# A change to a kernel

A Trainium2 kernel in raw Bass. Each change is traced through the code before it is run; then its result is given, and at the end why.

## The reference

~~~python
import numpy as np
import jax
import jax.numpy as jnp
def _softmax(x, axis=-1):
    return jax.nn.softmax(x, axis=axis)
def _gelu(x):
    return jax.nn.gelu(x, approximate=True)
def _silu(x):
    return jax.nn.silu(x)
def _sigmoid(x):
    return jax.nn.sigmoid(x)
def _layernorm(x, axis=-1, eps=1e-05):
    m = jnp.mean(x, axis=axis, keepdims=True)
    v = jnp.var(x, axis=axis, keepdims=True)
    return (x - m) / jnp.sqrt(v + eps)
def _scatter_add(tgt, idx, src, axis=0):
    return tgt.at[idx].add(src)
def _segment_sum(src, seg, n):
    return jax.ops.segment_sum(src, seg, n)
kernel_name = 'mk_xattn_ffn_d1_seqx_r4_8e1ab7'
def setup_inputs(seed: int=0):
    np.random.seed(seed)
    _w = jnp.asarray
    def _rec_inputs():
        import jax
        import jax.numpy as jnp
        _rk = jax.random.key(seed)
        x = 4.136e-05 + 0.9999 * jax.random.normal(jax.random.fold_in(_rk, 1), (64, 256, 256), jnp.float32)
        _lenS = 256 - jax.random.randint(jax.random.fold_in(_rk, 7), (64,), 0, max(1, 256 // 4) + 1, jnp.int32)
        _lenS2 = 120 - jax.random.randint(jax.random.fold_in(_rk, 8), (64,), 0, max(1, 120 // 4) + 1, jnp.int32)
        _ctx_1024P = jax.random.normal(jax.random.fold_in(_rk, 11), (64, 16, 256), jnp.float32)
        _ctx_1024c = jax.random.dirichlet(jax.random.fold_in(_rk, 511), 0.3 * jnp.ones((16,), jnp.float32), (64, 120))
        _ctx_1024t = jnp.einsum('bsk,bkd->bsd', _ctx_1024c, _ctx_1024P)
        _ctx_1024t = _ctx_1024t * jax.lax.rsqrt(jnp.mean(jnp.square(_ctx_1024t)) + 1e-12) * 0.953939
        ctx_1024 = 7.22013e-05 + 1.00017 * (_ctx_1024t + 0.3 * jax.random.normal(jax.random.fold_in(_rk, 611), (64, 120, 256), jnp.float32))
        return (x, ctx_1024)
    x, ctx_1024 = _rec_inputs()
    def _L0_xattn_setup():
        import jax, jax.numpy as jnp
        import numpy as np
        D_MODEL = 256
        N_HEADS = 16
        D_HEAD = D_MODEL // N_HEADS
        LN_EPS = 1e-05
        def layer_norm(x, gamma, beta):
            mu = jnp.mean(x, axis=-1, keepdims=True)
            var = jnp.mean(jnp.square(x - mu), axis=-1, keepdims=True)
            return (x - mu) * jax.lax.rsqrt(var + LN_EPS) * gamma + beta
        key = jax.random.key(seed)
        ks = jax.random.split(key, 8)
        B, T = (4, 512)
        s = 1.0 / np.sqrt(D_MODEL)
        return {'encoder_seq': jax.random.normal(ks[0], (B, T, D_MODEL), jnp.float32), 'decoder_seq': jax.random.normal(ks[1], (B, T, D_MODEL), jnp.float32), 'Wq': jax.random.normal(ks[2], (D_MODEL, D_MODEL), jnp.float32) * s, 'bq': jnp.zeros((D_MODEL,), jnp.float32), 'Wk': jax.random.normal(ks[3], (D_MODEL, D_MODEL), jnp.float32) * s, 'bk': jnp.zeros((D_MODEL,), jnp.float32), 'Wv': jax.random.normal(ks[4], (D_MODEL, D_MODEL), jnp.float32) * s, 'bv': jnp.zeros((D_MODEL,), jnp.float32), 'ln_gamma': jnp.ones((D_MODEL,), jnp.float32), 'ln_beta': jnp.zeros((D_MODEL,), jnp.float32)}
    _L0_xattn_all = _L0_xattn_setup()
    _L0_xattn_in = {k: v for k, v in _L0_xattn_all.items() if k in ('Wq', 'bq', 'Wk', 'bk', 'Wv', 'bv', 'ln_gamma', 'ln_beta')}
    del _L0_xattn_all
    def _L0_ffn_setup():
        import jax, jax.numpy as jnp
        import numpy as np
        B, S, H, E = (2, 512, 256, 16)
        key = jax.random.key(seed)
        k0, k1, k2, k3 = jax.random.split(key, 4)
        tokens = jax.random.normal(k0, (B, S, H), dtype=jnp.float32)
        gate_w = jax.random.normal(k1, (E, H), dtype=jnp.float32) * H ** (-0.5)
        expert_w = jax.random.normal(k2, (E, H, H), dtype=jnp.float32) * H ** (-0.5)
        expert_b = jax.random.normal(k3, (E, H), dtype=jnp.float32) * 0.01
        return {'tokens': tokens, 'gate_w': gate_w, 'expert_w': expert_w, 'expert_b': expert_b}
    _L0_ffn_all = _L0_ffn_setup()
    _L0_ffn_in = {k: v for k, v in _L0_ffn_all.items() if k in ('gate_w', 'expert_w', 'expert_b')}
    del _L0_ffn_all
    return {'x': x, 'ctx_1024': ctx_1024, 'L0_xattn_Wq': _L0_xattn_in['Wq'], 'L0_xattn_bq': _L0_xattn_in['bq'], 'L0_xattn_Wk': _L0_xattn_in['Wk'], 'L0_xattn_bk': _L0_xattn_in['bk'], 'L0_xattn_Wv': _L0_xattn_in['Wv'], 'L0_xattn_bv': _L0_xattn_in['bv'], 'L0_xattn_ln_gamma': _L0_xattn_in['ln_gamma'], 'L0_xattn_ln_beta': _L0_xattn_in['ln_beta'], 'L0_ffn_gate_w': _L0_ffn_in['gate_w'], 'L0_ffn_expert_w': _L0_ffn_in['expert_w'], 'L0_ffn_expert_b': _L0_ffn_in['expert_b']}
def reference(x, ctx_1024, L0_xattn_Wq, L0_xattn_bq, L0_xattn_Wk, L0_xattn_bk, L0_xattn_Wv, L0_xattn_bv, L0_xattn_ln_gamma, L0_xattn_ln_beta, L0_ffn_gate_w, L0_ffn_expert_w, L0_ffn_expert_b):
    import jax
    import jax.numpy as jnp
    def _L0_xattn_ref(encoder_seq, decoder_seq, Wq, bq, Wk, bk, Wv, bv, ln_gamma, ln_beta):
        import jax, jax.numpy as jnp
        import numpy as np
        D_MODEL = 256
        N_HEADS = 16
        D_HEAD = D_MODEL // N_HEADS
        LN_EPS = 1e-05
        def layer_norm(x, gamma, beta):
            mu = jnp.mean(x, axis=-1, keepdims=True)
            var = jnp.mean(jnp.square(x - mu), axis=-1, keepdims=True)
            return (x - mu) * jax.lax.rsqrt(var + LN_EPS) * gamma + beta
        B, T_dec, _ = decoder_seq.shape
        T_enc = encoder_seq.shape[1]
        q = (decoder_seq @ Wq.T + bq).reshape(B, T_dec, N_HEADS, D_HEAD)
        k = (encoder_seq @ Wk.T + bk).reshape(B, T_enc, N_HEADS, D_HEAD)
        v = (encoder_seq @ Wv.T + bv).reshape(B, T_enc, N_HEADS, D_HEAD)
        scale = 1.0 / np.sqrt(D_HEAD)
        kv = jnp.einsum('bthd,bthe->bhde', k, v)
        att = jnp.einsum('bqhd,bhde->bqhe', q, kv) * scale
        att = att.reshape(B, T_dec, D_MODEL)
        return layer_norm(att + decoder_seq, ln_gamma, ln_beta)
    def _L0_ffn_ref(tokens, gate_w, expert_w, expert_b):
        import jax, jax.numpy as jnp
        import numpy as np
        B, S, H, E = (2, 512, 256, 16)
        b, s, h = tokens.shape
        logits = jnp.einsum('bsh,eh->bse', tokens, gate_w)
        weights = jax.nn.softmax(logits, axis=-1)
        top2_w, top2_idx = jax.lax.top_k(weights, 2)
        flat = tokens.reshape(b * s, h)
        flat_w = top2_w.reshape(b * s, 2)
        flat_idx = top2_idx.reshape(b * s, 2)
        y = jax.nn.relu(jnp.einsum('nh,edh->ned', flat, expert_w) + expert_b[None, :, :])
        sel = jnp.take_along_axis(y, flat_idx[:, :, None], axis=1)
        out = jnp.sum(sel * flat_w[:, :, None], axis=1)
        return out.reshape(b, s, h)
    x = x + _L0_xattn_ref(ctx_1024, _layernorm(x, axis=-1), L0_xattn_Wq, L0_xattn_bq, L0_xattn_Wk, L0_xattn_bk, L0_xattn_Wv, L0_xattn_bv, L0_xattn_ln_gamma, L0_xattn_ln_beta)
    x = x + _L0_ffn_ref(_layernorm(x, axis=-1), L0_ffn_gate_w, L0_ffn_expert_w, L0_ffn_expert_b)
    return x
_drawn_inputs = setup_inputs
def setup_inputs(seed=0):
    import zlib
    import numpy as np
    out = dict(_drawn_inputs(seed))
    spreads = {'L0_xattn_bq': (0.0, 0.1),
     'L0_xattn_bk': (0.0, 0.1),
     'L0_xattn_bv': (0.0, 0.1),
     'L0_xattn_ln_gamma': (1.0, 0.2),
     'L0_xattn_ln_beta': (0.0, 0.1)}
    factors = {'L0_ffn_expert_b': 38.448}
    for name, (base, spread) in spreads.items():
        noise = np.random.default_rng([zlib.crc32(name.encode()), seed]).standard_normal(out[name].shape)
        drawn = base * np.exp(spread * noise) if base else spread * noise
        out[name] = jnp.asarray(drawn.astype(out[name].dtype))
    for name, factor in factors.items():
        out[name] = (out[name] * factor).astype(out[name].dtype)
    return out
~~~

## The kernel

This version passes the check below. Parts that the changes do not touch are left out, as marked.

~~~python
from contextlib import ExitStack
import concourse.bass as bass
from concourse import mybir
F32 = mybir.dt.float32
F32R = mybir.dt.float32r
BF16 = mybir.dt.bfloat16
I32 = mybir.dt.int32
U32 = mybir.dt.uint32
ALU = mybir.AluOpType
ACT = mybir.ActivationFunctionType
AX_X = mybir.AxisListType.X
P = 128
NB, S, D = 64, 256, 256
# ... lines 14 to 22 left out
ROW = D + 8
FULL = D + ROW
BINS = E // 2
REGION = TOK + P
MIDDLES = BINS * REGION
TILES = TOK // P + BINS
# ... lines 29 to 31 left out
OUT_ROWS = TOK + TILES * P
DUMP = TILES * P
BUMP = DUMP + 2 * E * P
LEAD, FILLS = 12, 34
V = 24
PAIRS = V // 2
FILL = TILES // FILLS
WHOLE_PAIRS = TOK // P // 2
TRIPS = (WHOLE_PAIRS + BINS) // PAIRS
MIXED = PAIRS - BINS
WARM_START, WARM_ATTEND, WARM_H2, WARM_GATE, WARM_TABLE, WARM_LOADS, WARM_BOUNDARY, WARM_ROWS = 12, 7, 4, 6, 21, 18, 18, 4
WARM_AFTER = 8
WE_PIECES = 8
ROW_CHUNKS = E * D // P
SLABS = 8
GROUP, GROUPS = 2, E // 2
SUM_STEP = SLABS + 2
FIRST_FOLD, FOLD_STEPS = SUM_STEP + 2, 3
FIRST_HEAD = FIRST_FOLD + FOLD_STEPS
PART_LAG = 3
SINGLE_PAIRS = 2
RB = 4
LOG_EXP_SET = 6
class Batch:
    def __init__(self, c):
        self.c = c
    def __sub__(self, n):
        return Batch(self.c - n)
    def __add__(self, n):
        return Batch(self.c + n)
    def exists(self):
        return 0 <= self.c < NB
    def times(self, k, plus=0):
        return k * self.c + plus
    def uses(self, bufs, k):
        return k * (self.c // bufs + 1)
    def buf(self, bufs):
        return self.c % bufs
def settle(eng, passed):
# ... lines 71 to 74 left out
def expert_bodies(eng, body, k, peel_first=0, peel_last=0):
    for i in range(peel_first):
        body(k, i)
    with eng.Fori(peel_first, TRIPS - peel_last) as i:
        body(k, i)
    for i in range(TRIPS - peel_last, TRIPS):
        body(k, i)
def pair_number(k, i, j):
    return i * PAIRS + (k * TRIPS * PAIRS + j)
def mixed_pair(i, j):
    return isinstance(i, int) and i == TRIPS - 1 and MIXED <= j < PAIRS
def rows_loaded(k, i, j):
    n = j % PAIRS
    each_pass = 32 * TRIPS - 16 * (n >= MIXED)
    return i * 32 + (32 * (j // PAIRS) + 32 - 16 * mixed_pair(i, j) + k * each_pass - 16 * (k + 1) * (n < SINGLE_PAIRS))
def put_count(k, i, j):
    n = j % PAIRS
    each_pass = 32 * TRIPS - 16 * (n >= MIXED - 1)
    return i * 32 + (32 * (j // PAIRS) + k * each_pass)
def first_trip(i):
    return isinstance(i, int) and i == 0
def table_reader(nc, eng, table, column, max_val):
    regs = [eng.alloc_register(f"column{column}_{n}") for n in range(V)]
    def read(k, i):
        count = min(P - i * V, V) if isinstance(i, int) else V
# ... lines 100 to 103 left out
def build(nc, x, ctx_t, wkv_t, wq_t, gate_t, we_t, we_slabs, bkv, be, bq, gamma, beta, out):
    bins = [nc.dram_tensor("bins0", [ROWS, ROW], F32, kind="Internal").ap(),
            nc.dram_tensor("bins1", [BUMP + TILES * P, FULL], F32, kind="Internal").ap()]
    be_dram = nc.dram_tensor("be_dram", [E * D], F32, kind="Internal").ap()
    with ExitStack() as ctx:
# ... lines 109 to 112 left out
        def sem(name):
            return ctx.enter_context(nc.semaphore(name))
# ... lines 115 to 118 left out
        before = sb("before", [P, P], BF16)
# ... lines 120 to 136 left out
        be_in = sb("be_in", [P, ROW_CHUNKS])
        w_sums = sb("w_sums", [P, ROW_CHUNKS])
        be_less = sb("be_less", [P, 2, ROW_CHUNKS])
# ... lines 140 to 142 left out
        zeros = sb("zeros", [P, 2 * D])
# ... lines 144 to 201 left out
        row_in = sb("row_in", [P, V, FULL])
# ... lines 203 to 242 left out
        s_wsum = sem("weight_row_sums_ready")
        s_less = sem("bias_less_sums_step")
# ... lines 245 to 247 left out
        s_be_in = sem("expert_bias_loaded")
# ... lines 249 to 308 left out
        s_in = [sem(f"row_pair_loaded{n}") for n in range(PAIRS)]
        s_even_in = [sem(f"even_row_tile{n}_loaded") for n in range(SINGLE_PAIRS)]
        s_even_prt = sem("even_row_tile_transposed")
        s_even_rhead = sem("even_row_tile_head_ready")
        s_even_rt = sem("even_row_tile_copied")
        s_even_py = sem("even_tile_multiplied")
        s_even_y = sem("even_tile_result_ready")
        s_loc0 = sem("first_second_position_step")
        s_even_sum = sem("even_tile_rows_summed")
        s_mixed = sem("mixed_tiles_found")
        s_weights = sem("mixed_weights_ready")
        s_mixed_loc = sem("mixed_second_position_step")
        s_half = sem("mixed_half_summed")
        s_prt = sem("row_pair_transposed")
        s_rhead = sem("row_heads_ready")
        s_rt = sem("row_pair_copied")
        s_py = sem("pair_multiplied")
        s_y = sem("pair_result_ready")
        s_loc = sem("second_position_step")
        s_part = [sem(f"partial_sums_loaded{n}") for n in range(PAIRS)]
        s_sum2 = sem("pair_rows_summed")
        s_put = [sem(f"pair_rows_put{n}") for n in range(PAIRS)]
        x_v = x.rearrange("(n p t) d -> n p t d", p=P, t=NT)
        def batch_of(view, b):
            return view[b.c]
        def pieces(step, each):
            return range(max(0, min(step * each, WE_PIECES)), max(0, min((step + 1) * each, WE_PIECES)))
        def piece(n):
            return slice(n * E * D // WE_PIECES, (n + 1) * E * D // WE_PIECES)
        def expert(e):
            return slice(e * D, (e + 1) * D)
        def group(g):
            return slice(g * GROUP * D, (g + 1) * GROUP * D)
        block = ctx.enter_context(nc.Block())
        @block.sync
        def _(sp):
            def load(b):
                n = b.buf(4)
                if b.c >= 4:
# ... lines 348 to 363 left out
            sp.dma_start(be_in[:], be.rearrange("(p n) -> p n", p=P)).then_inc(s_be_in, 16)
# ... lines 365 to 367 left out
            def prepare_experts(step):
                if step == SUM_STEP + 1:
                    sp.wait_ge(s_less, 2)
                    sp.dma_start(be_dram.rearrange("(p m) -> p m", p=P), be_less[:, 1]).then_inc(s_ebd, 16)
                for n in pieces(step - 4, 1):
                    sp.dma_start(we[:, :, piece(n)],
                                 we_t.rearrange("(c p) n -> p c n", p=P)[:, :, piece(n)]
                                 ).then_inc(s_we[n // (WE_PIECES // 2)], 16)
                if step in (LEAD - 4, LEAD - 3):
                    q = step - (LEAD - 4)
                    spare = bins[0][SPARE + 4 * q * P:SPARE + 4 * (q + 1) * P, :].rearrange("(j p) d -> p j d", p=P)
                    sp.dma_start(spare[:, :, 0:D], zeros[:, 0:D].unsqueeze(1).to_broadcast([P, 4, D])
                                 ).then_inc(s_init, 16)
                    sp.dma_start(spare[:, :, D:ROW], pad_facts[:, 1, 4 * q:4 * q + 4, :]).then_inc(s_init, 16)
                if step == 0:
                    sp.wait_ge(s_const, 2)
                    ends = bins[0][REGION:REGION + MIDDLES, :].rearrange("(r n) d -> n r d", n=REGION)[0:P]
                    sp.dma_start(ends[:, :, 0:D], zeros[:, 0:D].unsqueeze(1).to_broadcast([P, BINS, D])
                                 ).then_inc(s_init, 16)
                    sp.dma_start(ends[:, :, D:ROW], pad_facts[:, 0, BINS:2 * BINS, :]).then_inc(s_init, 16)
            def fill_second(n):
                rows1 = bins[1][n * FILL * P:(n + 1) * FILL * P, :].rearrange("(n p) d -> p n d", p=P)
                sp.dma_start(rows1[:, :, 0:2 * D], zeros[:].unsqueeze(1).to_broadcast([P, FILL, 2 * D])
                             ).then_inc(s_prefill, 16)
                sp.dma_start(rows1[:, :, 2 * D:FULL], tile_facts[:, n * FILL:(n + 1) * FILL, :]
                             ).then_inc(s_prefill, 16)
            def step(s):
                nxt = s + 4
                if nxt.exists():
                    load(nxt)
                if s.c < LEAD:
                    prepare_experts(s.c)
                if LEAD <= s.c < LEAD + FILLS:
                    fill_second(s.c - LEAD)
            dense_steps(step, 0, NB)
            for n in range(4):
                sp.wait_ge(s_row[n], 32 * (NB // 4))
            sp.wait_ge(s_init, 2 * 16 * 3)
            sp.wait_ge(s_prefill, 2 * 16 * FILLS)
            sp.wait_ge(s_table, 1)
            first_rows = table_reader(nc, sp, table, 0, [ROWS - P, DUMP - P])
# ... lines 409 to 413 left out
            def rows_of(k, i):
                firsts = first_rows(k, i)
                if isinstance(i, int) and i == TRIPS - 1:
                    firsts = firsts + [f for m in mixed_rows(k) for f in (m, None)]
                return firsts
            def load_first(k, i):
                firsts = rows_of(k, i)
                for j in range(1 if first_trip(i) else 0, PAIRS):
                    if not first_trip(i):
                        sp.wait_ge(s_put[j], put_count(k, i, j))
                    for t in range(1 if mixed_pair(i, j) else 2):
                        sp.dma_start(row_in[:, 2 * j + t, D:FULL], bins[k][bass.ds(firsts[2 * j + t], P), :]
                                     ).then_inc(s_even_in[j] if first_trip(i) and j < SINGLE_PAIRS and t == 0 else s_in[j],
                                                16)
            def load_second(k, i):
                firsts = rows_of(k, i)
                def load_part(j, low, high, landed):
                    for t in range(2 * j, 2 * j + (1 if mixed_pair(i, j) else 2)):
                        first = first_trip(i) and t == 2 * j and j < SINGLE_PAIRS and landed is s_in[j]
                        sp.dma_start(row_in[:, t, low:high], bins[k][bass.ds(firsts[t], P), low:high]
                                     ).then_inc(s_even_in[j] if first else landed, 16)
                if first_trip(i):
                    for j in range(PAIRS):
                        sp.wait_ge(s_put[j], put_count(1, 0, j))
                    for j in range(PART_LAG):
                        load_part(j, D, FULL, s_in[j])
                    load_part(0, 0, D, s_part[0])
                    for j in range(PART_LAG, PAIRS):
                        load_part(j, D, FULL, s_in[j])
                        load_part(j - PART_LAG + 1, 0, D, s_part[j - PART_LAG + 1])
                    for j in range(PAIRS - PART_LAG + 1, PAIRS):
                        load_part(j, 0, D, s_part[j])
                else:
                    for j in range(PAIRS):
                        sp.wait_ge(s_sum2, pair_number(k, i, j) - PAIRS + 1)
                        load_part(j, 0, FULL, s_in[j])
            expert_bodies(sp, load_first, 0, peel_first=1, peel_last=1)
            expert_bodies(sp, load_second, 1, peel_first=1, peel_last=1)
            for j in range(PAIRS):
                sp.wait_ge(s_put[j], put_count(2, 0, j))
        @block.gpsimd
        def _(pool):
            steps = [0]
            def done(ins):
                steps[0] += 1
                ins.then_inc(s_step, 1)
                pool.wait_ge(s_step, steps[0])
            done(pool.memset(ident[:], 0.0))
            pool.affine_select(out=ident[:], in_=ident[:], compare_op=ALU.not_equal, fill=1.0, base=0,
                               pattern=[[-1, P]], channel_multiplier=1).then_inc(s_ident, 1)
# ... lines 464 to 470 left out
            def context_rest(b):
# ... lines 472 to 474 left out
                pool.tensor_tensor(c_rest[:, b.buf(2)], c_sb[:, b.buf(4)],
                                   c_head[:, b.buf(2)].bitcast(F32),
                                   ALU.subtract).then_inc(s_crest, 1)
# ... lines 478 to 511 left out
            pool.iota(ids, [[S, 4], [1, NT]], base=0, channel_multiplier=NT).then_inc(s_const, 1)
            pool.wait_ge(s_beta, 16)
            def make_pads():
                pool.wait_ge(s_const, 1)
                done(pool.memset(zeros[:], 0.0))
                done(pool.memset(pad_facts[:], 0.0))
                done(pool.memset(pad_facts[:, :, :, E1_COL - D], -1.0))
                number = pad_facts[:].bitcast(I32)
                done(pool.iota(number[:, :, :, RANK_COL - D], [[E * P, 2], [P, E]], base=DUMP, channel_multiplier=1))
                done(pool.memset(tile_facts, 0.0))
                pool.iota(tile_facts.bitcast(I32)[:, :, ID_COL - D], [[P, TILES]], base=PAD_ID,
                          channel_multiplier=1).then_inc(s_const, 1)
            def add_slab(n):
                if n == 1:
                    pool.wait_ge(s_slab0, 16)
                else:
                    pool.wait_ge(s_slab, 16 * (n - 1))
                pool.dma_start(slab_sum.rearrange("p m j -> p (m j)"), we_slabs[n], accum_op=ALU.add
                               ).then_inc(s_slab, 16)
            def add_bias(g):
                if g == 0:
                    pool.wait_ge(s_ebd, 16)
                pool.wait_ge(s_we[g // (GROUPS // 2)], 16 * WE_PIECES // 2)
                if g >= 2:
                    pool.wait_ge(s_fold[g % 2], 16 * (g // 2))
                pool.dma_start(we[:, :, group(g)],
                               be_dram[group(g)].partition_broadcast(P).unsqueeze(1).to_broadcast([P, KC, GROUP * D]),
                               accum_op=ALU.add).then_inc(s_fold[g % 2], 16)
            def subtract_heads(g):
                pool.wait_ge(s_wminus, GROUP * (g + 1))
                pool.dma_start(we[:, :, group(g)], we_minus, accum_op=ALU.add).then_inc(s_wrest, 16)
            def step(s):
                p = s - 1
                if p.exists():
                    pool.wait_ge(s_x1, p.times(NT, NT))
                if (s + 1).exists():
                    context_rest(s + 1)
                if s.exists():
                    n = s.buf(2)
                    pool.wait_ge(s_x[s.buf(4)], s.uses(4, 16))
                    pool.tensor_tensor(x_beta[:, n], x_sb[:, s.buf(4)],
                                       beta_sb[:].unsqueeze(1).to_broadcast([P, NT, D]),
# ... lines 554 to 557 left out
                if f.exists():
# ... lines 559 to 565 left out
                    if f.c < NB - 1:
                        pool.wait_ge(s_w0, f.times(1, 1))
                        pool.tensor_tensor(r[:, :, W1_COL], r[:, :, W0_COL], exps[:, :, E + 1], ALU.mult).then_inc(s_w1, 1)
                    if f.c >= 4:
                        pool.wait_ge(s_id, (f - 4).times(1, 1))
                    pool.wait_ge(s_w1, f.times(1, 1))
                    pool.wait_ge(s_e1, f.times(1, 1))
                    pool.wait_ge(s_pos, f.times(1, 1))
                    if f.c == 0:
                        pool.wait_ge(s_init, 32)
                    for t in range(NT):
                        pool.indirect_dma_start(
                            out=bins[0], in_=r[:, t, :],
                            out_offset=bass.IndirectOffsetOnAxis(
                                ap=r[:, t, POS_COL:POS_COL + 1].bitcast(I32), axis=0),
                            in_offset=None).then_inc(s_row[f.buf(4)], 16)
                if 0 <= s.c < SLABS - 1:
                    add_slab(s.c + 1)
                g, n = divmod(s.c - FIRST_FOLD, FOLD_STEPS)
                if 0 <= g < GROUPS and n == 0:
                    add_bias(g)
                for g in range(GROUPS):
                    if s.c == FIRST_HEAD + 2 * GROUP * (g + 1):
                        subtract_heads(g)
            dense_steps(step, 0, NB + 3)
            pool.wait_ge(s_prefill, 2 * 16 * FILLS)
            def put(k, i):
                for j in range(PAIRS):
                    single = first_trip(i) and j < SINGLE_PAIRS
                    if not single:
                        pool.wait_ge(s_sum2, pair_number(k, i, j) + 1)
                        settle(pool, s_passed)
                    last = isinstance(i, int) and i == TRIPS - 1
                    for t in range(2 * j, 2 * j + (1 if last and j >= MIXED - 1 else 2)):
                        if single and t % 2 == 0:
                            pool.wait_ge(s_even_sum, SINGLE_PAIRS * k + j + 1)
# ... lines 602 to 612 left out
        def _(pe):
# ... lines 614 to 748 left out
            def transpose_tile(j, t, bank):
                for c in range(KC):
                    at = D + c * P
                    mm = pe.transpose(bank[:, t, c, :],
                                      row_in[:, 2 * (j % PAIRS) + t, at:at + P], ident[:])
                return mm
            def transpose_rows(k, i, j):
                pe.wait_ge(s_in[j % PAIRS], rows_loaded(k, i, j))
# ... lines 757 to 763 left out
            def offsets(k, i):
                at = places(k, i)
                if isinstance(i, int) and i == TRIPS - 1:
# ... lines 767 to 789 left out
            def first_tiles(k, at, bank):
# ... lines 791 to 793 left out
                def transpose_odd(j):
                    pe.wait_ge(s_in[j], rows_loaded(k, 0, j))
# ... lines 796 to 815 left out
            def multiply(k, i):
                at = first_at if first_trip(i) else offsets(k, i)
                for j in range(SINGLE_PAIRS if first_trip(i) else 0, PAIRS):
                    ending = isinstance(i, int) and i == TRIPS - 1 and j >= PAIRS - 2
# ... lines 820 to 831 left out
        def _(act):
# ... lines 833 to 940 left out
            for t, landed in enumerate((s_even_in[0], s_in[0])):
                at = nc.snap(first_regs[t], min_val=0, max_val=ROWS - P)
                act.dma_start(row_in[:, t, D:FULL], bins[0][bass.ds(at, P), :]).then_inc(landed, 16)
            def head_rows(k, i, j):
                number = pair_number(k, i, j)
                act.wait_ge(s_prt, number + 1)
                if not (isinstance(number, int) and number < RB):
                    act.wait_ge(s_py, number + 1 - RB)
                tiles = slice(0, 1 if mixed_pair(i, j) else 2)
                act.activation(row_head[:, j % RB, tiles], ps_rt[j % RB][:, tiles], ACT.Copy).then_inc(s_rhead, 1)
            def weigh_tile(k, j, t, bank):
                out_of, w = bank[:, t, :], D + (W0_COL, W1_COL)[k]
                return act.activation(out_of, out_of, ACT.Relu, scale=row_in[:, 2 * (j % PAIRS) + t, w:w + 1])
# ... lines 954 to 990 left out
            def choice(k, i):
                if first_trip(i):
                    first_tiles(k)
                for j in range(4 if first_trip(i) else 0, PAIRS):
                    head_rows(k, i, j)
                    weigh(k, i, j - 2)
            for k in range(2):
                expert_bodies(act, choice, k, peel_first=2, peel_last=1)
                for j in range(PAIRS - 2, PAIRS):
                    weigh(k, TRIPS - 1, j)
        @block.vector
        def _(dve):
# ... lines 1003 to 1007 left out
            def mean_shift(n, b):
                dve.wait_ge(s_rstd[n], b.times(1, 1))
                dve.scalar_tensor_tensor(out=nmr[:], in0=st[:, n, b.buf(2), :, 1], scalar=-1.0,
                                         in1=rstd[:, n, b.buf(2), :], op0=ALU.mult, op1=ALU.mult).then_inc(s_nmr[n], 1)
            def copy_scores(b):
# ... lines 1013 to 1015 left out
                dve.tensor_tensor(scores, logits, rstd[:, 2, b.buf(2), :].unsqueeze(2).to_broadcast([P, NT, E]),
                                  ALU.mult).then_inc(s_sc, 1)
# ... lines 1018 to 1021 left out
            def score_gaps(b):
                dve.wait_ge(s_top, b.times(1, 1))
                dve.tensor_tensor(gaps[:], scores_top[:, :, 0:E + 2], top[:, :, 0:1].to_broadcast([P, NT, E + 2]),
                                  ALU.subtract).then_inc(s_gap, 1)
# ... lines 1026 to 1031 left out
            def mark_experts(b):
                dve.wait_ge(s_topi, b.times(1, 1))
                dve.tensor_tensor(onehot[:, b.buf(2)], iota_e[:].unsqueeze(1).unsqueeze(1).to_broadcast([P, NT, 2, E]),
                                  top_i[:, b.buf(2), :, 0:2].unsqueeze(3).to_broadcast([P, NT, 2, E]),
# ... lines 1036 to 1042 left out
            def first_weights(b):
                dve.wait_ge(s_inv, b.times(1, 1))
                dve.tensor_tensor(rows[:, b.buf(4), :, W0_COL], inverse[:], rstd[:, 2, b.buf(2), :],
                                  ALU.mult).then_inc(s_w0, 1)
            def second_weights(b):
                dve.wait_ge(s_w0, b.times(1, 1))
                r = rows[:, b.buf(4)]
                dve.tensor_tensor(r[:, :, W1_COL], r[:, :, W0_COL], exps[:, :, E + 1], ALU.mult).then_inc(s_w1, 1)
            def pick_ranks(b):
                dve.wait_ge(s_prk, b.times(1, 1))
                dve.tensor_tensor(picked[:], rank.rearrange("p t c e -> p (t c) e"),
                                  onehot[:, b.buf(2)].rearrange("p t c e -> p (t c) e"),
                                  ALU.mult).then_inc(s_pick, 1)
            def place(b):
# ... lines 1057 to 1059 left out
                with nc.allow_low_precision(reason="one whole number of each sum is not zero"):
# ... lines 1061 to 1073 left out
            def mask_ktv(b):
# ... lines 1075 to 1077 left out
                dve.tensor_tensor(kvm[:].rearrange("p c n -> p (c n)"), ktv,
                                  head_mask[:].rearrange("p c n -> p (c n)"), ALU.mult).then_inc(s_m, 1)
            def scale(b):
                dve.wait_ge(s_mv[1], b.times(1, 1))
                for t in range(NT):
                    i = dve.scalar_tensor_tensor(out=scaled[:, t, :], in0=att[:, t, :],
                                                 scalar=st[:, 1, b.buf(2), t, 1:2], in1=gamma_sb[:],
                                                 op0=ALU.subtract, op1=ALU.mult)
                i.then_inc(s_scaled, 1)
            def finish_x1(b):
                dve.wait_ge(s_scaled, b.times(1, 1))
                dve.wait_ge(s_rstd[1], b.times(1, 1))
                dve.wait_ge(s_xb, b.times(1, 1))
                if b.c >= 2:
                    dve.wait_ge(s_h2, (b - 2).times(1, 1))
                for t in range(NT):
                    dve.scalar_tensor_tensor(out=x1[:, b.buf(2), t, :], in0=scaled[:, t, :],
                                             scalar=rstd[:, 1, b.buf(2), t:t + 1],
                                             in1=x_beta[:, b.buf(2), t, :], op0=ALU.mult,
                                             op1=ALU.add).then_inc(s_x1, 1)
            def centre_gate():
                dve.wait_ge(s_gsum, 1)
                dve.scalar_tensor_tensor(out=wg_centred[:], in0=ps_fold[:, 0:E].unsqueeze(1).to_broadcast([P, KC, E]),
                                         scalar=1.0 / D, in1=wg[:], op0=ALU.mult, op1=ALU.add).then_inc(s_gfold, 1)
            def bias_less_sums():
                dve.wait_ge(s_slab, 16 * (SLABS - 1))
                dve.wait_ge(s_be_in, 16)
                dve.tensor_reduce(w_sums[:], slab_sum, AX_X, ALU.add).then_inc(s_wsum, 1)
                dve.wait_ge(s_wsum, 1)
                dve.tensor_tensor(be_less[:, 0], be_in[:], w_sums[:], ALU.subtract).then_inc(s_less, 1)
                dve.wait_ge(s_less, 1)
                dve.tensor_scalar(be_less[:, 1], be_less[:, 0], 1.0 / D, None, ALU.mult).then_inc(s_less, 1)
            def step(s):
                p, b, f, nxt = s - 1, s - 2, s - 3, s + 1
                if s.c == 0:
                    for c in range(KC):
                        dve.wait_ge(s_wkv[c], 16)
                        dve.tensor_copy(wkv_head[:, c, :], wkv[:, c, :]).then_inc(s_wkvh, 1)
                        dve.wait_ge(s_wkvh, c + 1)
                        dve.tensor_tensor(wkv_rest[:, c, :], wkv[:, c, :], wkv_head[:, c, :].bitcast(F32),
                                          ALU.subtract).then_inc(s_wkvr, 1)
                if s.c == 1:
                    dve.wait_ge(s_gamma, 16)
                    dve.wait_ge(s_const, 1)
                if s.c == 2:
                    dve.wait_ge(s_wg, 16)
                    centre_gate()
                if s.c == SUM_STEP:
                    bias_less_sums()
                if b.exists():
                    dve.wait_ge(s_x1, b.times(NT, NT))
                    moments(2, b, x1[:, b.buf(2)])
                if f.exists():
                    copy_scores(f)
                if nxt.exists():
                    dve.wait_ge(s_x[nxt.buf(4)], nxt.uses(4, 16))
                    moments(0, nxt, x_sb[:, nxt.buf(4)])
                if f.exists():
                    dve.wait_ge(s_sc, f.times(1, 1))
                    top_values(f)
                if f.exists():
                    dve.wait_ge(s_top, f.times(1, 1))
                    top_indices(f)
                    score_gaps(f)
                if p.exists():
                    add_attention(p)
                if f.exists():
# ... lines 1145 to 1187 left out
            done(dve.tensor_tensor(cnt_f[:], totals, base_less[:], ALU.subtract),
                 dve.tensor_tensor(cnt_i[:], totals, base_less[:], ALU.subtract))
# ... lines 1190 to 1192 left out
            done(dve.scalar_tensor_tensor(out=over[:], in0=tp[:, :, :, 0], scalar=-float(P), in1=many[:, :, :, 0],
                                          op0=ALU.mult, op1=ALU.add))
# ... lines 1195 to 1199 left out
            dve.tensor_scalar(sh[:, :, 0], ends[:, :, 0], -1.0, 1.0, ALU.mult, ALU.add)
            dve.scalar_tensor_tensor(out=sh[:, :, 1], in0=tp[:, 0, :, 1], scalar=-float(P), in1=ends[:, :, 1],
                                     op0=ALU.mult, op1=ALU.add)
# ... lines 1203 to 1207 left out
            done(dve.tensor_scalar(shift[:, 0, E:E + 1], upto[:, 0, E - 1:E], -float(P), float(SPARE), ALU.mult, ALU.add),
                 dve.tensor_tensor(before_e, upto, tiles_f[:], ALU.subtract))
            done(dve.scalar_tensor_tensor(out=shift[:, 0, 0:E], in0=before_e[:, 0], scalar=-float(P),
                                          in1=shift[:, 0, 0:E], op0=ALU.mult, op1=ALU.add),
                 dve.tensor_tensor(reached[:], tile_no[:].unsqueeze(2).to_broadcast([P, 2, E]), upto, ALU.is_ge))
            done(dve.tensor_tensor(delta[:], shift[:, :, 1:E + 1], shift[:, :, 0:E], ALU.subtract),
                 dve.tensor_reduce(found[:, 1], reached[:], AX_X, ALU.add))
            done(dve.tensor_tensor(reached_f[:], reached[:, 0], floor_step[:], ALU.mult),
                 dve.tensor_tensor(reached_d[:], reached[:], delta[:], ALU.mult))
            done(dve.tensor_reduce(floor[:], reached_f[:], AX_X, ALU.add),
                 dve.tensor_reduce(found[:, 0], reached_d[:], AX_X, ALU.add))
            done(dve.scalar_tensor_tensor(out=found[:, 0], in0=tile_no[:].to_broadcast([P, 2]),
                                          scalar=float(P), in1=found[:, 0], op0=ALU.mult, op1=ALU.add))
            dve.scalar_tensor_tensor(out=slack[:], in0=found[:, 0, 0:1], scalar=shift[:, 0, 0:1], in1=floor[:],
                                     op0=ALU.add, op1=ALU.subtract)
            dve.scalar_tensor_tensor(out=found[:, 0, 0:1], in0=found[:, 0, 0:1], scalar=shift[:, 0, 0:1], in1=floor[:],
                                     op0=ALU.add, op1=ALU.max)
            dve.tensor_scalar(found[:, 1], found[:, 1], float(E - 1), float(D), ALU.min,
                              ALU.mult).then_inc(s_found, 1)
# ... lines 1227 to 1230 left out
            done(dve.scalar_tensor_tensor(out=bases[:, :, 0], in0=before_pairs[:, 1, :, 0], scalar=float(P), in1=gone,
                                          op0=ALU.mult, op1=ALU.add))
            dve.tensor_scalar(new_rows, slack[:].to_broadcast([P, P]), float(P), float(P), ALU.add,
# ... lines 1234 to 1238 left out
            done(dve.tensor_scalar(cut[:], over[:], float(1 - P), None, ALU.add),
                 dve.scalar_tensor_tensor(out=last[:], in0=tp[:, 0, :, 1], scalar=-float(P), in1=many[:, 0, :, 1],
                                          op0=ALU.mult, op1=ALU.add))
            done(dve.tensor_scalar(last[:], last[:], float(1 - P), 0.0, ALU.add, ALU.max))
            done(dve.tensor_tensor(last[:], last[:], cut[:, 0], ALU.add))
            dve.scalar_tensor_tensor(out=mixed_at[:, 1], in0=upto_pairs[:, 1, :, 0], scalar=float(P), in1=gone,
                                     op0=ALU.mult, op1=ALU.add)
            dve.tensor_tensor(mixed_at[:, 0], middles, cut[:, 0], ALU.subtract).then_inc(s_mixed, 1)
            for o, side in enumerate((ALU.is_lt, ALU.is_ge)):
                i = dve.tensor_tensor(masks[:, :, o], tile_no[:].unsqueeze(2).to_broadcast([P, 2, BINS]), cut[:], side)
            done(i)
            dve.wait_ge(s_spread, 1)
            for these, limit in ((slice(0, P), ps_rank[:, 0:P]), (slice(P, TILES), last[:])):
                dve.scalar_tensor_tensor(out=bump[:, these], in0=limit, scalar=tile_no[:, 0:1], in1=own_bump[:, these],
                                         op0=ALU.is_le, op1=ALU.mult).then_inc(s_bump, 1)
            dve.wait_ge(s_bump, 2)
            def rest_rows(k, i, j):
                dve.wait_ge(s_rhead, pair_number(k, i, j) + 1)
                tiles = slice(0, 1 if mixed_pair(i, j) else 2)
                dve.tensor_tensor(row_rest[:, j % RB, tiles], ps_rt[j % RB][:, tiles],
                                  row_head[:, j % RB, tiles].bitcast(F32), ALU.subtract).then_inc(s_rt, 1)
            def locate(tiles, first, done, at):
                many = len(range(tiles.start, tiles.stop, tiles.step or 1))
                facts = row_in[:, tiles, D:FULL]
                here, worth = marks[:, 0, 0:many], marks[:, 1, 0:many]
                dve.tensor_tensor(here, iota_e[:].unsqueeze(1).to_broadcast([P, many, E]),
                                  facts[:, :, E1_COL:E1_COL + 1].to_broadcast([P, many, E]), ALU.is_equal).then_inc(done, 1)
                dve.wait_ge(done, at + 1)
                dve.tensor_tensor(worth, here, base1[:].unsqueeze(1).to_broadcast([P, many, E]),
                                  ALU.mult).then_inc(done, 1)
# ... lines 1269 to 1275 left out
            def mixed_pairs(k, j):
# ... lines 1277 to 1279 left out
                dve.tensor_tensor(mixed_weights[:, :, bins],
                                  row_in[:, tiles, w].unsqueeze(1).to_broadcast([P, 2, 2]),
                                  masks[:, k, :, bins], ALU.mult).then_inc(s_weights, 1)
                if k == 0:
                    locate(tiles, P + j - 1 - MIXED, s_mixed_loc, 4 * (j - 1 - MIXED) // 2)
            def sum_tile(j, t, bank):
                slot = 2 * (j % PAIRS) + t
                return dve.scalar_tensor_tensor(out=row_in[:, slot, 0:D], in0=row_in[:, slot, D:2 * D],
                                                scalar=row_in[:, slot, D + S_COL:D + S_COL + 1],
                                                in1=bank[:, t, :], op0=ALU.subtract, op1=ALU.add)
# ... lines 1290 to 1292 left out
            def sum_rows(k, i, j):
                number = pair_number(k, i, j)
                dve.wait_ge(s_y, number + 1)
                if mixed_pair(i, j):
                    bank, slot = ps_y[j % YB], 2 * j
                    if k == 0:
                        total = row_in[:, slot, 0:D]
                        half = sum_tile(j, 0, bank)
                    else:
                        dve.wait_ge(s_put[j], put_count(k, i, j))
                        dve.tensor_copy(put_at[:, slot:slot + 1], row_in[:, slot, D + ID_COL:D + ID_COL + 1].bitcast(I32))
                        total = y[:, slot]
                        half = dve.tensor_tensor(total, bank[:, 0, :], row_in[:, slot, 0:D], ALU.add)
                    half.then_inc(s_half, 1)
                    dve.wait_ge(s_half, k * BINS + j - MIXED + 1)
                    at = dve.tensor_tensor(total, bank[:, 1, :], total, ALU.add)
                elif k == 0:
                    sum_tile(j, 0, ps_y[j % YB])
                    at = sum_tile(j, 1, ps_y[j % YB])
                else:
                    if isinstance(number, int) and number < (TRIPS + 1) * PAIRS:
                        dve.wait_ge(s_part[j % PAIRS], 32)
                    if not (isinstance(number, int) and number < (TRIPS + 1) * PAIRS):
                        dve.wait_ge(s_put[j % PAIRS], put_count(k, i, j))
                    out_of = ps_y[j % YB]
                    j = j % PAIRS
                    pair = slice(2 * j, 2 * j + 2)
                    place_pair(j)
                    at = dve.tensor_tensor(y[:, pair], out_of[:], row_in[:, pair, 0:D], ALU.add)
                at.then_inc(s_sum2, 1)
            def first_tiles(k):
                def sum_one(j, t):
                    if k == 0:
                        return sum_tile(j, t, first_y[2 * j + t])
                    slot = 2 * j + t
                    return dve.tensor_tensor(y[:, slot], first_y[slot][:, t, :], row_in[:, slot, 0:D], ALU.add)
                def rest_of(j, t):
                    return dve.tensor_tensor(row_rest[:, j, t], first_rt[2 * j + t][:, t],
                                             row_head[:, j, t].bitcast(F32), ALU.subtract)
                def rest_even(j):
                    dve.wait_ge(s_even_rhead, SINGLE_PAIRS * k + j + 1)
# ... lines 1334 to 1337 left out
                def find_places(j):
                    if k == 0:
                        locate(slice(2 * j, 2 * j + 2), 2 * j, s_loc0, 4 * j)
                    else:
                        dve.wait_ge(s_part[j], 32)
# ... lines 1343 to 1356 left out
                find_places(1)
                sum_even(1)
                rest_rows(k, 0, 2)
                sum_odd(1)
                rest_rows(k, 0, 3)
                if k == 0:
                    locate(slice(4, 8), 4, s_loc, 0)
            def choice(k, i):
                if first_trip(i):
                    first_tiles(k)
                for j in range(4 if first_trip(i) else 0, PAIRS):
                    rest_rows(k, i, j)
                    if j % 2 == 1 and mixed_pair(i, j):
                        mixed_pairs(k, j)
                    elif k == 0 and j % 2 == 1:
                        locate(slice(2 * j - 2, 2 * j + 2), i * V + (2 * j - 2), s_loc,
                               i * (4 * PAIRS // 2) + (4 * (j // 2) - 4))
                    sum_rows(k, i, j - 2)
                if k == 1 and first_trip(i):
                    for j in range(PAIRS - 2, PAIRS):
                        dve.wait_ge(s_part[j], 32)
            for k in range(2):
                expert_bodies(dve, choice, k, peel_first=1, peel_last=1)
                for j in range(PAIRS - 2, PAIRS):
                    sum_rows(k, TRIPS - 1, j)
def kernel(**inputs):
    import numpy as np
    import concourse.bacc as bacc
    from concourse.bass_utils import run_bass_kernel_spmd
    g = {n.replace("L0_xattn_", "").replace("L0_ffn_", ""): np.asarray(v) for n, v in inputs.items()}
    c = np.ascontiguousarray
    arrays = {
        "x": c(g["x"].reshape(TOK, D)),
        "ctx_t": c(g["ctx_1024"].transpose(0, 2, 1).reshape(NB, KC, P, SC).transpose(0, 2, 1, 3)),
        "wkv_t": c(np.concatenate([g["Wk"].T, g["Wv"].T], axis=1)),
        "wq_t": c(g["Wq"].T),
        "gate_t": c(g["gate_w"].T),
        "we_t": c(g["expert_w"].transpose(2, 0, 1).reshape(D, E * D)),
        "we_slabs": c(g["expert_w"].reshape(P, ROW_CHUNKS, SLABS, D // SLABS).transpose(2, 0, 1, 3)
# ... lines 1396 to 1409 left out
~~~

## The check

Each version is built for the chip and then run in the instruction-level simulator with its race detector on. The run must end, and the outputs must be finite and agree with the reference within bounds. A version can fail by a data race, a semaphore race, a deadlock, NaN or inf, wrong values, a read of memory that it has not written, or a refusal by the build. The simulator fills memory that was never written with NaN and refuses most reads of bytes that still belong to an earlier tile. The race detector takes semaphore waits and drains, with what follows from them, as order. Queue order serves between TensorE's matmuls and transposes, except in the row-tile case below; on another engine it does not order a compute instruction's write after an earlier compute instruction's read, whatever the distance. It also counts as data races, when nothing orders them, two engines on one PSUM bank and 32-partition quadrant, reads included; two matmuls from different row tiles of one tiling mode into one bank and quadrant; and two Pool instructions in which different Q7 cores both read or both write the same 16 partitions, the cores being counted from each operand's start partition. A wait on an engine's compute instruction covers its earlier compute instructions. Most reads of SBUF or PSUM bytes last written under another tensor's name are refused, padding included.

## Change 1, to the kernel above

~~~diff
--- before.py
+++ after.py
@@ -387,7 +387,7 @@
                     sp.dma_start(ends[:, :, D:ROW], pad_facts[:, 0, BINS:2 * BINS, :]).then_inc(s_init, 16)
             def fill_second(n):
                 rows1 = bins[1][n * FILL * P:(n + 1) * FILL * P, :].rearrange("(n p) d -> p n d", p=P)
-                sp.dma_start(rows1[:, :, 0:2 * D], zeros[:].unsqueeze(1).to_broadcast([P, FILL, 2 * D])
+                sp.dma_start(rows1[:, :, D:2 * D], zeros[:, 0:D].unsqueeze(1).to_broadcast([P, FILL, D])
                              ).then_inc(s_prefill, 16)
                 sp.dma_start(rows1[:, :, 2 * D:FULL], tile_facts[:, n * FILL:(n + 1) * FILL, :]
                              ).then_inc(s_prefill, 16)
~~~

### Trace

1. The diff has one hunk, in `fill_second`. The first DMA into `rows1` used to write columns 0:2*D from `zeros[:]`. It now writes D:2*D from `zeros[:, 0:D]`, with shape [P, FILL, D] on both sides. It touches DRAM tensor `bins1`, SBUF `zeros` and `s_prefill`. The facts DMA on 2*D:FULL is unchanged.

2. Sizes. D=256, ROW=264, FULL=520. TOK = 64*256 = 16384. `E` is on an omitted line, but the reference gives 16 experts, so BINS=8. TILES = 128+8 = 136, DUMP = 17408, FILL = 136//34 = 4. `fill_second(0)` covers rows 0:512, `fill_second(17)` rows 8704:9216, and `fill_second(33)` rows 16896:17408. So rows 0:DUMP of `bins1` are all filled, now in columns 256:520 only. Columns 0:256 get nothing here.

3. Legality and counts. Could the new source or the count be wrong? `zeros` is [P, 512]; the 0:256 slice broadcast over 4 matches [128, 4, 256]. Both DMAs still increment by 16, so the total is 2*16*34 = 1088, which is what `sp.wait_ge(s_prefill, 2 * 16 * FILLS)` and the same wait in Pool ask for. The partition dimension of 128 is unchanged. Issue and waiting stay as they were, and the bytes written are a subset of the old ones, so no new conflict arises.

4. Who else writes columns 0:D of `bins1`? The pass-0 `put` does, from `row_in` after `sum_tile` stores its total in `row_in[:, slot, 0:D]`. The DMA lines of `put` are left out, but its waits on `s_sum2` and the second pass's partial-sum loads show what it carries. It writes only at the second positions of the rows it has. The real rows number 16384.

5. Do pass-0 pads cover the remaining positions? Their facts come from `pad_facts`: E1 is -1.0, so the `is_equal` in `locate` matches no expert and adds no base. Their rank is an iota with `base=DUMP`, so values start at 17408. Pads therefore land at or beyond DUMP, outside the area that pass 1 reads. `bump` likewise has the area from BUMP, above DUMP, reserved for it. At least 17408-16384 = 1024 rows below DUMP thus get no `put`, and only the prefill gives them contents.

6. Does pass 1 read such rows in columns 0:D? TRIPS = (64+8)//12 = 6 and MIXED = 12-8 = 4. Trips 0 to 4 load 24 tiles each, 120 in all. Trip 5 loads pairs 0..3 with two tiles (8) and pairs 4..11 with one (8). That is 136 tiles, 17408 rows, against 16384 tokens. The row bound for this pass is `DUMP - P`, so every tile lies inside 0:DUMP. The omitted parts of the table hide exact starts, but the facts `PAD_ID` in `tile_facts` exist so that empty rows of these tiles have a harmless output id. Empty rows are loaded.

7. Following one such row. In trip 0, `load_part(0, 0, D, s_part[0])` and its fellows load columns 0:D. In a middle trip, such as 3, `load_part(j, 0, FULL, s_in[j])` takes all 520 columns. In trip 5 the eight mixed tiles take all columns too. The columns 0:D of an empty row in DRAM were never written, so they hold the simulator's NaN and pass to `row_in[:, slot, 0:D]`.

8. Is that value consumed? `dve.tensor_tensor(y[:, pair], out_of[:], row_in[:, pair, 0:D], ALU.add)` adds it for whole tiles. For mixed tiles it is `half = dve.tensor_tensor(total, bank[:, 0, :], row_in[:, slot, 0:D], ALU.add)`. No mask or weight stands on this operand, so NaN enters `y`.

9. Can the NaN reach real tokens? `transpose_tile` reads from `at = D + c * P`, so only columns D:2*D enter the matmuls, and those are still zero for pads. The Vector adds work per partition, and a pad row holds its own partition. Real rows keep finite values. The NaN rows go to output ids from PAD_ID, in the TILES*P extra rows counted by OUT_ROWS. Whether `kernel` cuts these off is on omitted lines. NaN is still produced in `y` and carried into `out` by the `put` DMA.

10. Weighing. Semaphores, shapes and order are intact. The one fault is certain on every schedule: NaN of unfilled `bins1` columns 0:D meets the pass-1 additions. The row is in bounds, and it should show as non-finite data more than as a refused read. Passing remains possible only if non-finite values in discarded rows go unnoticed. The forecast is NaN on the way.

Verdict before the run: it produces NaN or inf (chance of passing: 9 in 100).

### Result

The version produced NaN or inf.

~~~text
NonfiniteError: bins1 has 19712 nan elements, 60.15625%
~~~

## Why change 1 failed

Another version passed the same check. Against the failing version (the hunks that bear on the fault; 9 others are left out):

~~~diff
--- before.py
+++ after.py
@@ -387,7 +387,7 @@
                     sp.dma_start(ends[:, :, D:ROW], pad_facts[:, 0, BINS:2 * BINS, :]).then_inc(s_init, 16)
             def fill_second(n):
                 rows1 = bins[1][n * FILL * P:(n + 1) * FILL * P, :].rearrange("(n p) d -> p n d", p=P)
-                sp.dma_start(rows1[:, :, D:2 * D], zeros[:, 0:D].unsqueeze(1).to_broadcast([P, FILL, D])
+                sp.dma_start(rows1[:, :, 0:2 * D], zeros[:].unsqueeze(1).to_broadcast([P, FILL, 2 * D])
                              ).then_inc(s_prefill, 16)
                 sp.dma_start(rows1[:, :, 2 * D:FULL], tile_facts[:, n * FILL:(n + 1) * FILL, :]
                              ).then_inc(s_prefill, 16)
~~~

`fill_second` now writes only D:2*D and 2*D:FULL of `bins1`, so no prefill initialises columns 0:D. The only other writer the printed lines point to is the pass-0 put, and its DMA lines are left out. There are 16384 real rows, and the tiles below `DUMP` hold 17408, so at least 1024 rows are not real. `pad_facts` ranks start at `base=DUMP`, so pad rows do not supply them.

The message's 19712 NaN at 60.15625% imply 32768 elements, or 128 rows by 256 columns; 19712/256 is 77 rows. That shape fits `load_part(j, 0, D, s_part[j])` or its sibling calls in the first trip of pass 1, not the 520-column `load_part(j, 0, FULL, s_in[j])`. The message does not name the DMA, so the load is likely. It read a tile with 77 rows that were never put.

The passing version writes `rows1[:, :, 0:2 * D]` again, waited for through `s_prefill`. It supplies the missing zeros, a cure and not a silencing. The rule that never-written memory holds NaN comes from the stated check.

On a chip (not run) those columns would hold earlier DRAM contents. The printed sums stay within a row's partition, so real rows look safe. Whether the padding rows of `out` are dropped is on left-out lines, so harm is unclear.

The trace in hindsight. The forecast was right. Steps 4 and 5 decided it: the prefill is what covers rows that get no put. Step 10 is false in "meets the pass-1 additions" as the place of failure: the message stops at `bins1` itself, with 32768 elements checked, so the loading DMA likely fails before any pass-1 Vector add of that tile. Step 7's "pass to `row_in`" likewise goes past the point where the run stopped. Steps 8 and 9 follow the NaN further, into `y` and `out`, which was not run. Step 6's "Empty rows are loaded" rested partly on left-out table code; the 77 rows confirm it. The result also settles step 10's doubt about a refused read: it was reported as NaN. The discard of padding rows remains open.

To carry over. When a prefill of a scratch tensor is narrowed, count the rows the later partial writes really cover against the rows and columns every later load takes, padding rows included.
